# Quantised-activation transpose moved from the sync DMA queue to TensorE, with a PSUM bank freed by packing both down-projection outputs

A Trainium2 kernel in raw Bass, reviewed for correctness before it was run.

## The reference

~~~python
import numpy as np
import jax
import jax.numpy as jnp
def _softmax(x, axis=-1):
    return jax.nn.softmax(x, axis=axis)
def _gelu(x):
    return jax.nn.gelu(x, approximate=True)
def _silu(x):
    return jax.nn.silu(x)
def _sigmoid(x):
    return jax.nn.sigmoid(x)
def _layernorm(x, axis=-1, eps=1e-05):
    m = jnp.mean(x, axis=axis, keepdims=True)
    v = jnp.var(x, axis=axis, keepdims=True)
    return (x - m) / jnp.sqrt(v + eps)
def _scatter_add(tgt, idx, src, axis=0):
    return tgt.at[idx].add(src)
def _segment_sum(src, seg, n):
    return jax.ops.segment_sum(src, seg, n)
kernel_name = 'mk_cond_seq_d1_seqx_r4_0b3fc7'
def setup_inputs(seed: int=0):
    np.random.seed(seed)
    _w = jnp.asarray
    def _rec_inputs():
        import jax
        import jax.numpy as jnp
        _rk = jax.random.key(seed)
        x = -0.0003929 + 0.9999 * jax.random.normal(jax.random.fold_in(_rk, 1), (128, 64, 256), jnp.float32)
        _lenS = 64 - jax.random.randint(jax.random.fold_in(_rk, 7), (128,), 0, max(1, 64 // 4) + 1, jnp.int32)
        _lenS2 = 64 - jax.random.randint(jax.random.fold_in(_rk, 8), (128,), 0, max(1, 64 // 4) + 1, jnp.int32)
        cond_256 = -0.0209273 + 1.04763 * jax.random.normal(jax.random.fold_in(_rk, 11), (128, 64), jnp.float32)
        return (x, cond_256)
    x, cond_256 = _rec_inputs()
    def _L0_cond_setup():
        import jax, jax.numpy as jnp
        import numpy as np
        EPS = 1e-06
        def act_quant(x):
            scale = 127.0 / jnp.clip(jnp.max(jnp.abs(x), axis=-1, keepdims=True), 1e-05, None)
            return jnp.clip(jnp.round(x * scale), -128.0, 127.0) / scale
        def weight_quant(w):
            scale = 1.0 / jnp.clip(jnp.mean(jnp.abs(w)), 1e-05, None)
            return jnp.clip(jnp.round(w * scale), -1.0, 1.0) / scale
        key = jax.random.key(seed)
        k0, k1, k2, k3, k4 = jax.random.split(key, 5)
        B, S, D, FF, C = (4, 1024, 256, 1024, 64)
        return {'x': jax.random.normal(k0, (B, S, D), jnp.float32), 'cond': jax.random.normal(k1, (B, C), jnp.float32), 'norm_w': jax.random.normal(k2, (D, C), jnp.float32) * 0.02, 'up_w': jax.random.normal(k3, (2 * FF, D), jnp.float32) * 0.02, 'down_w': jax.random.normal(k4, (D, FF), jnp.float32) * 0.02}
    _L0_cond_all = _L0_cond_setup()
    _L0_cond_in = {k: v for k, v in _L0_cond_all.items() if k in ('norm_w', 'up_w', 'down_w')}
    del _L0_cond_all
    return {'x': x, 'cond_256': cond_256, 'L0_cond_norm_w': _L0_cond_in['norm_w'], 'L0_cond_up_w': _L0_cond_in['up_w'], 'L0_cond_down_w': _L0_cond_in['down_w']}
def reference(x, cond_256, L0_cond_norm_w, L0_cond_up_w, L0_cond_down_w):
    import jax
    import jax.numpy as jnp
    def _L0_cond_ref(x, cond, norm_w, up_w, down_w):
        import jax, jax.numpy as jnp
        import numpy as np
        EPS = 1e-06
        def act_quant(x):
            scale = 127.0 / jnp.clip(jnp.max(jnp.abs(x), axis=-1, keepdims=True), 1e-05, None)
            return jnp.clip(jnp.round(x * scale), -128.0, 127.0) / scale
        def weight_quant(w):
            scale = 1.0 / jnp.clip(jnp.mean(jnp.abs(w)), 1e-05, None)
            return jnp.clip(jnp.round(w * scale), -1.0, 1.0) / scale
        scale = cond @ norm_w.T + 1.0
        ms = jnp.mean(x * x, axis=-1, keepdims=True)
        h = x * (scale[:, None, :] * jax.lax.rsqrt(ms + EPS))
        u = h @ up_w.T
        val, gate = jnp.split(u, 2, axis=-1)
        h = val * jax.nn.gelu(gate, approximate=False)
        hq = h + jax.lax.stop_gradient(act_quant(h) - h)
        wq = down_w + jax.lax.stop_gradient(weight_quant(down_w) - down_w)
        y = hq @ wq.T
        return y + x
    x = _L0_cond_ref(x, cond_256, L0_cond_norm_w, L0_cond_up_w, L0_cond_down_w)
    return x
_drawn_inputs = setup_inputs
def setup_inputs(seed=0):
    import zlib
    import numpy as np
    out = dict(_drawn_inputs(seed))
    spreads = {}
    factors = {'cond_256': 8.0, 'L0_cond_norm_w': 8.0}
    for name, (base, spread) in spreads.items():
        noise = np.random.default_rng([zlib.crc32(name.encode()), seed]).standard_normal(out[name].shape)
        drawn = base * np.exp(spread * noise) if base else spread * noise
        out[name] = jnp.asarray(drawn.astype(out[name].dtype))
    for name, factor in factors.items():
        out[name] = (out[name] * factor).astype(out[name].dtype)
    return out
~~~

## The kernel before

This version passed the check below.

~~~python
import concourse.bass as bass
from concourse import mybir
from contextlib import ExitStack
def cond_bitlinear_ffn(nc: bass.Bass, x, condT, norm_wT, up_wT, down_wT, out):
    fp32, fp16, bf16 = mybir.dt.float32, mybir.dt.float16, mybir.dt.bfloat16
    int16, int32 = mybir.dt.int16, mybir.dt.int32
    ALU, ACT, AX = mybir.AluOpType, mybir.ActivationFunctionType, mybir.AxisListType
    P = 128
    B, S, D = x.shape
    C = condT.shape[0]
    FF = down_wT.shape[0]
    KD = D // P
    NF = FF // P
    NG = 4
    TOK = NG * P
    NT = B * S // TOK
    G = NT * NG
    BT = TOK // S
    SP_B = P // BT
    CW = 512
    NJ = FF // CW
    VAL, GATE = 0, 1
    AHEAD = 2
    HS, QS, US = 3, 3, 3
    EPS = 1e-6
    QMIN = 1e-5
    TINY = 1e-30
    W_TOP, H_TOP = 2.0 ** 14, 2.0 ** 10
    EXP_BITS = 0x7F800000
    x_tiles = x.rearrange("b s d -> (b s) d").rearrange("(t p n) d -> t p (n d)", p=P, n=NG)
    out_tiles = out.rearrange("b s d -> (b s) d").rearrange("(t p n) d -> t p (n d)", p=P, n=NG)
    scale_dram = nc.dram_tensor("scale_dram", [B, D], fp32).ap()
    ctx = ExitStack()
    with ctx:
        def sb(name, shape, dt):
            return ctx.enter_context(nc.sbuf_tensor(name, shape, dt))
        def pb(name, shape, dt=fp32):
            return ctx.enter_context(nc.psum_tensor(name, shape, dt))
        def sem(name):
            return ctx.enter_context(nc.semaphore(name))
        ident = sb("ident", [P, P], fp32)
        ones = sb("ones", [P, P], fp32)
        half_neg = sb("half_neg", [P, NG], fp32)
        eps = sb("eps", [P, NG], fp32)
        table = sb("table", [P, 1], fp32)
        cond_sb = sb("cond_sb", [C, B], fp32)
        norm_sb = sb("norm_sb", [C, D], fp32)
        cond_rep = sb("cond_rep", [C, BT, SP_B], fp32)
        scale_nat = sb("scale_nat", [P, D], fp32)
        scale_tok = sb("scale_tok", [P, 2, D], fp32)
        smax = sb("smax", [P, 1], fp32)
        wmax = sb("wmax", [P, NJ, KD, 2], fp32)
        top = sb("top", [1, 1 + 2 * NJ], fp32)
        top_low = sb("top_low", [1, 1 + 2 * NJ], fp32)
        top_pow = sb("top_pow", [1, 1 + 2 * NJ], fp32)
        power = sb("power", [P, 1 + 2 * NJ], fp32)
        recip = sb("recip", [P, 1 + 2 * NJ], fp32)
        comp = sb("comp", [P, NJ, 2], fp32)
        w_in = sb("w_in", [P, NJ, KD, 2, CW], fp32)
        w_hi = sb("w_hi", [P, NJ, KD, 2, CW], fp16)
        w_lo = sb("w_lo", [P, NJ, KD, 2, CW], fp16)
        dw = sb("dw", [P, NF, D], fp32)
        dw_abs = sb("dw_abs", [P, NF, D], bf16)
        dw_int = sb("dw_int", [P, NF, D], int16)
        dw_q = sb("dw_q", [P, NF, D], bf16)
        dsum = sb("dsum", [P, 1], fp32)
        dmean = sb("dmean", [P, 1], fp32)
        drec = sb("drec", [P, 1], fp32)
        dmean127 = sb("dmean127", [P, 1], fp32)
        x_sb = sb("x_sb", [P, 4, NG, D], fp32)
        squares_out = sb("squares_out", [P, 2, NG, D], fp32)
        msq = sb("msq", [P, 2, NG], fp32)
        msq_eps = sb("msq_eps", [P, 2, NG], fp32)
        rms = sb("rms", [P, 2, NG], fp32)
        rms_s = sb("rms_s", [P, 2, NG], fp32)
        h = sb("h", [P, 2, D], fp32)
        h_hl = sb("h_hl", [P, 2, 2, D], fp16)
        hT = sb("hT", [P, HS, 2, KD, P], fp16)
        gel = sb("gel", [P, US, CW], fp32)
        act_h = sb("act_h", [P, 2, NJ, CW], fp32)
        tmax = sb("tmax", [P, 2], fp32)
        tclip = sb("tclip", [P, 2], fp32)
        trec = sb("trec", [P, 2], fp32)
        deq = sb("deq", [P, 8], fp32)
        q_int = sb("q_int", [P, 2, FF], int16)
        q_bf = sb("q_bf", [P, 2, FF], bf16)
        qT = sb("qT", [P, QS, NF, P], bf16)
        y_sc = sb("y_sc", [P, 2, D], fp32)
        y_out = sb("y_out", [P, 2, NG, D], fp32)
        ps_gate = [pb(f"ps_gate{i}", [P, CW]) for i in range(US)]
        ps_val = [pb(f"ps_val{i}", [P, CW]) for i in range(US)]
        ps_y = [pb(f"ps_y{i}", [P, CW]) for i in range(2)]
        ps_awake, ps_row, ps_col = ps_gate[0], ps_gate[2], ps_val[2]
        cond_loaded = sem("cond_loaded")
        w_loaded = [[sem(f"w_loaded{j}{k}") for k in range(KD)] for j in range(NJ)]
        dw_loaded = sem("dw_loaded")
        x_loaded = [sem(f"x_loaded{i}") for i in range(4)]
        scale_stored = sem("scale_stored")
        scale_loaded = [sem(f"scale_loaded{i}") for i in range(2)]
        hT_loaded = [sem(f"hT_loaded{i}") for i in range(HS)]
        qT_loaded = [sem(f"qT_loaded{i}") for i in range(QS)]
        y_stored = [sem(f"y_stored{i}") for i in range(2)]
        const_ready = sem("const_ready")
        rms_step = sem("rms_step")
        rms_ready = sem("rms_ready")
        lo_ready = sem("lo_ready")
        y_summed = sem("y_summed")
        setup_step = sem("setup_step")
        rep_ready = sem("rep_ready")
        scale_ready = sem("scale_ready")
        scale0_ready = sem("scale0_ready")
        wmax_ready = sem("wmax_ready")
        smax_ready = sem("smax_ready")
        top_ready = sem("top_ready")
        recip_ready = sem("recip_ready")
        comp_ready = sem("comp_ready")
        wlo_ready = sem("wlo_ready")
        drec_ready = sem("drec_ready")
        dw_ready = sem("dw_ready")
        rms_s_ready = sem("rms_s_ready")
        hmul_ready = sem("hmul_ready")
        h_ready = sem("h_ready")
        tmax_ready = sem("tmax_ready")
        tclip_ready = sem("tclip_ready")
        trec_ready = sem("trec_ready")
        deq_ready = sem("deq_ready")
        qint_ready = sem("qint_ready")
        q_ready = sem("q_ready")
        table_ready = sem("table_ready")
        msq_ready = sem("msq_ready")
        whi_ready = sem("whi_ready")
        hi_ready = sem("hi_ready")
        gelu_ready = sem("gelu_ready")
        dsum_ready = sem("dsum_ready")
        dwint_ready = sem("dwint_ready")
        y_scaled = sem("y_scaled")
        cond_ready = sem("cond_ready")
        row_ready = sem("row_ready")
        spread_ready = sem("spread_ready")
        dtotal_ready = sem("dtotal_ready")
        gate_ready = sem("gate_ready")
        val_ready = sem("val_ready")
        y_ready = sem("y_ready")
        block = ctx.enter_context(nc.Block())
        @block.sync
        def _(sp):
            def load_x(t):
                if t >= 4:
                    sp.wait_ge(y_summed, NG * (t - 3))
                sp.dma_start(x_sb[:, t % 4, :, :].rearrange("p n d -> p (n d)"), x_tiles[t, :, :])\
                    .then_inc(x_loaded[t % 4], 16)
            def load_scale(t):
                if t == 1:
                    sp.wait_ge(scale_stored, 16)
                if t >= 2:
                    sp.wait_ge(hmul_ready, NG * (t - 1))
                rows = scale_dram[BT * t:BT * (t + 1), :].unsqueeze(1).broadcast_to([BT, SP_B, D])
                sp.dma_start(scale_tok[:, t % 2, :], rows).then_inc(scale_loaded[t % 2], 16)
            def turn_h(g):
                sp.wait_ge(lo_ready, g + 1)
                if g >= HS:
                    sp.wait_ge(val_ready, NJ * (g - HS + 1))
                sp.dma_start_transpose(out=hT[:, g % HS, :, :, :].rearrange("p s k t -> p (s k) t"),
                                       in_=h_hl[:, g % 2, :, :].rearrange("p s d -> p (s d)"))\
                    .then_inc(hT_loaded[g % HS], 16)
            def turn_q(g):
                sp.wait_ge(q_ready, g + 1)
                if g >= QS:
                    sp.wait_ge(y_ready, g - QS + 1)
                sp.dma_start_transpose(out=qT[:, g % QS, :, :], in_=q_bf[:, g % 2, :])\
                    .then_inc(qT_loaded[g % QS], 16)
            def store(t):
                sp.wait_ge(y_summed, NG * (t + 1))
                sp.dma_start(out_tiles[t, :, :], y_out[:, t % 2, :, :].rearrange("p n d -> p (n d)"))\
                    .then_inc(y_stored[t % 2], 16)
            sp.dma_start(cond_sb[:, :], condT).then_inc(cond_loaded, 16)
            sp.dma_start(norm_sb[:, :], norm_wT).then_inc(cond_loaded, 16)
            for j in range(NJ):
                for k in range(KD):
                    sp.dma_start(w_in[:, j, k, :, :], up_wT[:, j, k, :, :]).then_inc(w_loaded[j][k], 16)
            sp.wait_ge(scale_ready, 1)
            sp.dma_start(scale_dram, scale_nat[:, :]).then_inc(scale_stored, 16)
            load_x(1)
            turn_h(0)
            turn_h(1)
            sp.dma_start(dw[:, :, :], down_wT.rearrange("(f p) d -> p f d", p=P)).then_inc(dw_loaded, 16)
            load_scale(1)
            load_x(2)
            load_x(3)
            for g in range(G):
                t, n = g // NG, g % NG
                if g + AHEAD < G:
                    turn_h(g + AHEAD)
                if g >= 1:
                    turn_q(g - 1)
                if n == 2 and t + 2 < NT:
                    load_scale(t + 2)
                if n == 3 and t >= 1:
                    store(t - 1)
                    if t + 3 < NT:
                        load_x(t + 3)
            turn_q(G - 1)
            for n in range(NG):
                sp.wait_ge(y_summed, NG * (NT - 1) + n + 1)
                sp.dma_start(out_tiles[NT - 1, :, n * D:(n + 1) * D], y_out[:, (NT - 1) % 2, n, :])\
                    .then_inc(y_stored[(NT - 1) % 2], 16)
            sp.wait_ge(y_stored[0], 16 * (NT // 2))
            sp.wait_ge(y_stored[1], 16 * (NT // 2 - 1 + NG))
        @block.gpsimd
        def _(pool):
            def rms_of(t):
                pool.wait_ge(msq_ready, t + 1)
                nc.gpsimd.tensor_tensor(msq_eps[:, t % 2, :], msq[:, t % 2, :], eps[:, :], ALU.add)\
                    .then_inc(rms_step, 1)
                pool.wait_ge(rms_step, t + 1)
                if t >= 2:
                    pool.wait_ge(rms_s_ready, t - 1)
                nc.gpsimd.tensor_tensor(rms[:, t % 2, :], msq_eps[:, t % 2, :], half_neg[:, :], ALU.pow)\
                    .then_inc(rms_ready, 1)
            def low_part(g):
                pool.wait_ge(hi_ready, g + 1)
                nc.gpsimd.tensor_tensor(h_hl[:, g % 2, 1, :], h[:, g % 2, :], h_hl[:, g % 2, 0, :], ALU.subtract)\
                    .then_inc(lo_ready, 1)
            def sum_y(g):
                t, n = g // NG, g % NG
                if n == 0 and t >= 2:
                    pool.wait_ge(y_stored[t % 2], 16 * (t // 2))
                pool.wait_ge(y_scaled, g + 1)
                nc.gpsimd.tensor_tensor(y_out[:, t % 2, n, :], y_sc[:, g % 2, :], x_sb[:, t % 4, n, :], ALU.add)\
                    .then_inc(y_summed, 1)
            nc.gpsimd.memset(half_neg[:, :], -0.5).then_inc(const_ready, 1)
            nc.gpsimd.memset(eps[:, :], EPS).then_inc(const_ready, 1)
            nc.gpsimd.memset(ident[:, :], 0.0).then_inc(const_ready, 1)
            nc.gpsimd.memset(ones[:, :], 1.0).then_inc(const_ready, 1)
            pool.wait_ge(const_ready, 4)
            nc.gpsimd.affine_select(out=ident[:, :], in_=ident[:, :], compare_op=ALU.not_equal, fill=1.0,
                                    base=0, pattern=[[-1, P]], channel_multiplier=1).then_inc(const_ready, 1)
            rms_of(0)
            low_part(0)
            low_part(1)
            for g in range(G + 3):
                if g + AHEAD < G:
                    low_part(g + AHEAD)
                if g >= 3:
                    sum_y(g - 3)
                if g % NG == 1 and g // NG + 1 < NT:
                    rms_of(g // NG + 1)
        @block.scalar
        def _(act):
            def square(t, n):
                if n == 0:
                    act.wait_ge(x_loaded[t % 4], 16 * (t // 4 + 1))
                    if t >= 2:
                        act.wait_ge(rms_ready, t - 1)
                return nc.scalar.activation(squares_out[:, t % 2, n, :], x_sb[:, t % 4, n, :], ACT.Square, scale=D ** -0.5,
                                            accum_out=msq[:, t % 2, n:n + 1])
            def high_part(g):
                act.wait_ge(hmul_ready, g + 1)
                if g >= 2:
                    act.wait_ge(hT_loaded[(g - 2) % HS], 16 * ((g - 2) // HS + 1))
                nc.scalar.copy(h_hl[:, g % 2, 0, :], h[:, g % 2, :]).then_inc(hi_ready, 1)
            def w_high(j):
                act.wait_ge(recip_ready, 2 + j)
                for s in (GATE, VAL):
                    col = 1 + 2 * j + s
                    nc.scalar.activation(w_hi[:, j, :, s, :], w_in[:, j, :, s, :], ACT.Copy,
                                         scale=recip[:, col:col + 1]).then_inc(whi_ready, 1)
            def gelu(u):
                j = u % NJ
                if u < NJ:
                    act.wait_ge(comp_ready, j + 1)
                if u >= US:
                    act.wait_ge(h_ready, u - US + 1)
                act.wait_ge(gate_ready, u + 1)
                nc.scalar.activation(gel[:, u % US, :], ps_gate[u % US][:, :], ACT.Gelu,
                                     scale=comp[:, j, GATE:GATE + 1]).then_inc(gelu_ready, 1)
            def scale_y(g):
                if g >= 2:
                    act.wait_ge(y_summed, g - 1)
                act.wait_ge(deq_ready, g + 1)
                act.wait_ge(y_ready, g + 1)
                nc.scalar.activation(y_sc[:, g % 2, :], ps_y[g % 2][:, 0:D], ACT.Copy,
                                     scale=deq[:, g % 8:g % 8 + 1]).then_inc(y_scaled, 1)
            nc.scalar.dma_start(x_sb[:, 0, :, :].rearrange("p n d -> p (n d)"), x_tiles[0, :, :])\
                .then_inc(x_loaded[0], 16)
            act.wait_ge(const_ready, 1)
            nc.scalar.activation(table[:, :], half_neg[:, 0:1], ACT.Gelu).then_inc(table_ready, 1)
            for n in range(NG):
                ins = square(0, n)
            ins.then_inc(msq_ready, 1)
            high_part(0)
            high_part(1)
            w_high(0)
            w_high(1)
            for g in range(G + 3):
                if 1 <= g <= G:
                    gelu(NJ * g - 1)
                if g + AHEAD < G:
                    high_part(g + AHEAD)
                if g >= 3:
                    scale_y(g - 3)
                if g == 1:
                    act.wait_ge(dw_loaded, 16)
                    nc.scalar.activation(dw_abs[:, :, :], dw[:, :, :], ACT.Abs, accum_out=dsum[:, :])\
                        .then_inc(dsum_ready, 1)
                if g == 2:
                    act.wait_ge(drec_ready, 1)
                    nc.scalar.activation(dw_int[:, :, :], dw[:, :, :], ACT.Copy, scale=drec[:, 0:1])\
                        .then_inc(dwint_ready, 1)
                t, n = g // NG + 1, g % NG
                if t < NT and n < 2:
                    square(t, 2 * n)
                    ins = square(t, 2 * n + 1)
                    if n == 1:
                        ins.then_inc(msq_ready, 1)
                if g < G:
                    gelu(NJ * g)
        @block.vector
        def _(dve):
            count = [0]
            def chain(ins):
                count[0] += 1
                ins.then_inc(setup_step, 1)
                dve.wait_ge(setup_step, count[0])
            def power_of_two(lo, hi, above):
                chain(nc.vector.tensor_scalar(top_low[:, lo:hi], top[:, lo:hi], TINY, 1.0 / above, ALU.max, ALU.mult))
                nc.vector.tensor_scalar(top_pow[:, lo:hi].bitcast(int32), top_low[:, lo:hi].bitcast(int32), EXP_BITS,
                                        None, ALU.bitwise_and).then_inc(top_ready, 1)
            def take_power(lo, hi, i):
                dve.wait_ge(spread_ready, i + 1)
                chain(nc.vector.tensor_copy(power[:, lo:hi], ps_col[:, lo:hi]))
                nc.vector.reciprocal(recip[:, lo:hi], power[:, lo:hi]).then_inc(recip_ready, 1)
            def scales():
                dve.wait_ge(cond_ready, 1)
                nc.vector.tensor_scalar(scale_nat[:, :], ps_y[0][:, 0:D], 1.0, None, ALU.add).then_inc(scale_ready, 1)
                dve.wait_ge(scale_ready, 1)
                nc.vector.tensor_reduce(smax[:, :], scale_nat[:, :], AX.X, ALU.max, apply_absolute_value=True)\
                    .then_inc(smax_ready, 1)
                nc.vector.tensor_scalar(scale_tok[:, 0, :], ps_y[1][:, 0:D], 1.0, None, ALU.add)\
                    .then_inc(scale0_ready, 1)
            def weight_max(j, k):
                dve.wait_ge(w_loaded[j][k], 16)
                nc.vector.tensor_reduce(wmax[:, j, k, :], w_in[:, j, k, :, :], AX.X, ALU.max,
                                        apply_absolute_value=True).then_inc(wmax_ready, 1)
            def weight_power(j):
                lo, hi = 1 + 2 * j, 3 + 2 * j
                dve.wait_ge(row_ready, 2 + j)
                chain(nc.vector.tensor_reduce(top[:, lo:hi],
                                              ps_row[0:1, :].rearrange("o (k s p) -> o s k p", k=KD, s=2),
                                              AX.XY, ALU.max))
                power_of_two(lo, hi, W_TOP)
                take_power(lo, hi, 1 + j)
            def weight_low(j):
                lo = 1 + 2 * j
                for i, s in enumerate((GATE, VAL)):
                    dve.wait_ge(whi_ready, 2 * j + i + 1)
                    nc.vector.scalar_tensor_tensor(w_lo[:, j, :, s, :], w_in[:, j, :, s, :],
                                                   recip[:, lo + s:lo + s + 1], w_hi[:, j, :, s, :],
                                                   ALU.mult, ALU.subtract).then_inc(wlo_ready, 1)
                dve.wait_ge(recip_ready, 2 + j)
                nc.vector.tensor_scalar(comp[:, j, :], power[:, lo:lo + 2], power[:, 0:1], None, ALU.mult)\
                    .then_inc(comp_ready, 1)
            def scale_rms(t):
                dve.wait_ge(rms_ready, t + 1)
                nc.vector.tensor_scalar(rms_s[:, t % 2, :], rms[:, t % 2, :], recip[:, 0:1], None, ALU.mult)\
                    .then_inc(rms_s_ready, 1)
            def scale_h(g):
                t, n = g // NG, g % NG
                if n == 0:
                    dve.wait_ge(rms_s_ready, t + 1)
                    dve.wait_ge(x_loaded[t % 4], 16 * (t // 4 + 1))
                    if t == 0:
                        dve.wait_ge(scale0_ready, 1)
                    else:
                        dve.wait_ge(scale_loaded[t % 2], 16 * ((t + 1) // 2 if t % 2 else t // 2))
                if g >= 2:
                    dve.wait_ge(lo_ready, g - 1)
                nc.vector.scalar_tensor_tensor(h[:, g % 2, :], x_sb[:, t % 4, n, :], rms_s[:, t % 2, n:n + 1],
                                               scale_tok[:, t % 2, :], ALU.mult, ALU.mult).then_inc(hmul_ready, 1)
            def combine(u):
                g, j = u // NJ, u % NJ
                if u < NJ:
                    dve.wait_ge(comp_ready, j + 1)
                dve.wait_ge(gelu_ready, u + 1)
                dve.wait_ge(val_ready, u + 1)
                nc.vector.scalar_tensor_tensor(act_h[:, g % 2, j, :], ps_val[u % US][:, :], comp[:, j, VAL:VAL + 1],
                                               gel[:, u % US, :], ALU.mult, ALU.mult).then_inc(h_ready, 1)
            def token_scale(g):
                i = g % 2
                dve.wait_ge(h_ready, NJ * (g + 1))
                nc.vector.tensor_reduce(tmax[:, i:i + 1], act_h[:, i, :, :], AX.XY, ALU.max,
                                        apply_absolute_value=True).then_inc(tmax_ready, 1)
                dve.wait_ge(tmax_ready, g + 1)
                nc.vector.tensor_scalar(tclip[:, i:i + 1], tmax[:, i:i + 1], QMIN, None, ALU.max)\
                    .then_inc(tclip_ready, 1)
                dve.wait_ge(tclip_ready, g + 1)
                nc.vector.reciprocal(trec[:, i:i + 1], tclip[:, i:i + 1]).then_inc(trec_ready, 1)
            def dequant_scale(g):
                if g >= 8:
                    dve.wait_ge(y_scaled, g - 7)
                nc.vector.tensor_scalar(deq[:, g % 8:g % 8 + 1], tclip[:, g % 2:g % 2 + 1], dmean127[:, 0:1], None,
                                        ALU.mult).then_inc(deq_ready, 1)
            def quantise(g):
                i = g % 2
                dve.wait_ge(trec_ready, g + 1)
                nc.vector.tensor_scalar(q_int[:, i, :], act_h[:, i, :, :].rearrange("p j c -> p (j c)"),
                                        trec[:, i:i + 1], 127.0, ALU.mult, ALU.mult).then_inc(qint_ready, 1)
                if g >= 2:
                    dve.wait_ge(qT_loaded[(g - 2) % QS], 16 * ((g - 2) // QS + 1))
                dve.wait_ge(qint_ready, g + 1)
                nc.vector.tensor_copy(q_bf[:, i, :], q_int[:, i, :]).then_inc(q_ready, 1)
            def down_weight_mean():
                dve.wait_ge(dtotal_ready, 1)
                chain(nc.vector.tensor_scalar(dmean[:, :], ps_y[1][:, 0:1], 1.0 / (D * FF), QMIN, ALU.mult, ALU.max))
                nc.vector.reciprocal(drec[:, :], dmean[:, :]).then_inc(drec_ready, 1)
                chain(nc.vector.tensor_scalar(dmean127[:, :], dmean[:, :], 1.0 / 127.0, None, ALU.mult))
            def ternary_down_weights():
                dve.wait_ge(dwint_ready, 1)
                nc.vector.tensor_scalar(dw_q[:, :, :], dw_int[:, :, :], 1.0, -1.0, ALU.min, ALU.max)\
                    .then_inc(dw_ready, 1)
            dve.wait_ge(cond_loaded, 32)
            nc.vector.tensor_copy(cond_rep[:, :, :], cond_sb[:, 0:BT].unsqueeze(2).broadcast_to([C, BT, SP_B]))\
                .then_inc(rep_ready, 1)
            scales()
            dve.wait_ge(row_ready, 1)
            chain(nc.vector.tensor_reduce(top[:, 0:1], ps_row[0:1, 0:P], AX.X, ALU.max))
            power_of_two(0, 1, H_TOP)
            take_power(0, 1, 0)
            weight_max(0, 0)
            dve.wait_ge(recip_ready, 1)
            scale_rms(0)
            scale_h(0)
            scale_h(1)
            weight_max(0, 1)
            weight_power(0)
            weight_max(1, 0)
            weight_low(0)
            weight_max(1, 1)
            weight_power(1)
            weight_low(1)
            for g in range(G + 1):
                if g + AHEAD < G:
                    if (g + AHEAD) % NG == 0:
                        scale_rms((g + AHEAD) // NG)
                    scale_h(g + AHEAD)
                if g >= 1:
                    combine(NJ * g - 1)
                    token_scale(g - 1)
                    if g == 2:
                        down_weight_mean()
                        dequant_scale(0)
                    if g >= 2:
                        dequant_scale(g - 1)
                    quantise(g - 1)
                if g < G:
                    combine(NJ * g)
                if g == 2:
                    ternary_down_weights()
        @block.tensor
        def _(pe):
            def keep_awake(n):
                for _ in range(n):
                    nc.tensor.transpose(ps_awake[:, 0:P], ident[:, :], ident[:, :])
            def rows_of(columns):
                for i, col in enumerate(columns):
                    ins = nc.tensor.transpose(ps_row[0:1, i * P:(i + 1) * P], col, ident[:, :])
                ins.then_inc(row_ready, 1)
            def spread(lo, hi, i):
                pe.wait_ge(top_ready, i + 1)
                nc.tensor.matmul(ps_col[:, lo:hi], ones[0:1, :], top_pow[:, lo:hi], start=True, stop=True)\
                    .then_inc(spread_ready, 1)
            def weight_rows(j):
                pe.wait_ge(wmax_ready, KD * (j + 1))
                rows_of([wmax[:, j, k, s:s + 1] for k in range(KD) for s in (VAL, GATE)])
                spread(1 + 2 * j, 3 + 2 * j, 1 + j)
            def project(bank, g, j, s):
                hs = hT[:, g % HS, :, :, :]
                for k in range(KD):
                    nc.tensor.matmul(bank[:, :], hs[:, 0, k, :], w_hi[:, j, k, s, :], start=(k == 0), stop=False)
                    if g == 0 and k == 0:
                        pe.wait_ge(wlo_ready, 2 * j + (1 if s == GATE else 2))
                    nc.tensor.matmul(bank[:, :], hs[:, 0, k, :], w_lo[:, j, k, s, :], start=False, stop=False)
                for k in range(KD):
                    ins = nc.tensor.matmul(bank[:, :], hs[:, 1, k, :], w_hi[:, j, k, s, :], start=False,
                                           stop=(k == KD - 1))
                return ins
            def unit(u):
                g, j = u // NJ, u % NJ
                if u >= US:
                    pe.wait_ge(gelu_ready, u - US + 1)
                if g == 0:
                    pe.wait_ge(whi_ready, 2 * j + 1)
                if j == 0:
                    pe.wait_ge(hT_loaded[g % HS], 16 * (g // HS + 1))
                project(ps_gate[u % US], g, j, GATE).then_inc(gate_ready, 1)
                if u >= US:
                    pe.wait_ge(h_ready, u - US + 1)
                if g == 0:
                    pe.wait_ge(whi_ready, 2 * j + 2)
                project(ps_val[u % US], g, j, VAL).then_inc(val_ready, 1)
            def down(g):
                if g == 0:
                    pe.wait_ge(dw_ready, 1)
                if g >= 2:
                    pe.wait_ge(y_scaled, g - 1)
                pe.wait_ge(qT_loaded[g % QS], 16 * (g // QS + 1))
                for f in range(NF):
                    ins = nc.tensor.matmul(ps_y[g % 2][:, 0:D], qT[:, g % QS, f, :], dw_q[:, f, :], start=(f == 0),
                                           stop=(f == NF - 1))
                ins.then_inc(y_ready, 1)
            pe.wait_ge(const_ready, 5)
            keep_awake(10)
            pe.wait_ge(cond_loaded, 32)
            nc.tensor.matmul(ps_y[0][:, 0:D], cond_sb[:, :], norm_sb[:, :], start=True, stop=True)
            pe.wait_ge(rep_ready, 1)
            nc.tensor.matmul(ps_y[1][:, 0:D], cond_rep[:, :, :].rearrange("c b s -> c (b s)"), norm_sb[:, :],
                             start=True, stop=True).then_inc(cond_ready, 1)
            keep_awake(4)
            pe.wait_ge(smax_ready, 1)
            rows_of([smax[:, :]])
            spread(0, 1, 0)
            keep_awake(16)
            weight_rows(0)
            keep_awake(16)
            weight_rows(1)
            for g in range(G + 2):
                if g < G:
                    for j in range(NJ):
                        unit(NJ * g + j)
                if g == 1:
                    pe.wait_ge(dsum_ready, 1)
                    nc.tensor.matmul(ps_y[1][:, 0:1], ones[:, :], dsum[:, :], start=True, stop=True)\
                        .then_inc(dtotal_ready, 1)
                if g >= 2:
                    down(g - 2)
def chunks_first(up_w):
    ff, k = 512, 128
    w = up_w.reshape(2, up_w.shape[0] // (2 * ff), ff, up_w.shape[1] // k, k)
    return w.transpose(4, 1, 3, 0, 2).copy()
def kernel(x, cond_256, L0_cond_norm_w, L0_cond_up_w, L0_cond_down_w):
    import numpy as _np
    import concourse.bacc as _bacc
    from concourse import mybir as _mybir
    from concourse.bass_utils import run_bass_kernel_spmd as _run
    nc = _bacc.Bacc("TRN2", target_bir_lowering=False, num_devices=1)
    laid_out = {
        "x": _np.ascontiguousarray(x),
        "condT": _np.ascontiguousarray(_np.asarray(cond_256).T),
        "norm_wT": _np.ascontiguousarray(_np.asarray(L0_cond_norm_w).T),
        "up_wT": chunks_first(_np.ascontiguousarray(L0_cond_up_w)),
        "down_wT": _np.ascontiguousarray(_np.asarray(L0_cond_down_w).T),
    }
    args = [nc.dram_tensor(name, a.shape, _mybir.dt.from_np(a.dtype), kind="ExternalInput").ap()
            for name, a in laid_out.items()]
    out = nc.dram_tensor("out", laid_out["x"].shape, _mybir.dt.float32, kind="ExternalOutput").ap()
    cond_bitlinear_ffn(nc, *args, out)
    r = _run(nc, [laid_out], core_ids=[0])
    return r.results[0]["out"]
~~~

## The change

The quantised activations `q_bf` are no longer transposed by DMA on the sync queue. TensorE transposes them in eight 128×128 bf16 blocks into a PSUM bank `ps_q`, and ScalarE copies that bank into `qT`. The two `ps_y` outputs become halves of one bank to make room, and `down` waits for the previous token group's evacuation before it writes. This removes a DMA round trip per group and leaves the sync queue only the `h` transposes, loads and stores.

~~~diff
--- before.py
+++ after.py
@@ -38,8 +38,9 @@
             return ctx.enter_context(nc.psum_tensor(name, shape, dt))
         def sem(name):
             return ctx.enter_context(nc.semaphore(name))
         ident = sb("ident", [P, P], fp32)
+        ident_bf = sb("ident_bf", [P, P], bf16)
         ones = sb("ones", [P, P], fp32)
         half_neg = sb("half_neg", [P, NG], fp32)
         eps = sb("eps", [P, NG], fp32)
         table = sb("table", [P, 1], fp32)
@@ -88,20 +89,22 @@
         y_sc = sb("y_sc", [P, 2, D], fp32)
         y_out = sb("y_out", [P, 2, NG, D], fp32)
         ps_gate = [pb(f"ps_gate{i}", [P, CW]) for i in range(US)]
         ps_val = [pb(f"ps_val{i}", [P, CW]) for i in range(US)]
-        ps_y = [pb(f"ps_y{i}", [P, CW]) for i in range(2)]
+        ps_both = pb("ps_y", [P, 2, D])
+        ps_y = [ps_both[:, i, :] for i in range(2)]
+        ps_q = pb("ps_q", [P, NF, P], bf16)
         ps_awake, ps_row, ps_col = ps_gate[0], ps_gate[2], ps_val[2]
         cond_loaded = sem("cond_loaded")
         w_loaded = [[sem(f"w_loaded{j}{k}") for k in range(KD)] for j in range(NJ)]
         dw_loaded = sem("dw_loaded")
         x_loaded = [sem(f"x_loaded{i}") for i in range(4)]
         scale_stored = sem("scale_stored")
         scale_loaded = [sem(f"scale_loaded{i}") for i in range(2)]
         hT_loaded = [sem(f"hT_loaded{i}") for i in range(HS)]
-        qT_loaded = [sem(f"qT_loaded{i}") for i in range(QS)]
         y_stored = [sem(f"y_stored{i}") for i in range(2)]
         const_ready = sem("const_ready")
+        identb_ready = sem("identb_ready")
         rms_step = sem("rms_step")
         rms_ready = sem("rms_ready")
         lo_ready = sem("lo_ready")
         y_summed = sem("y_summed")
@@ -140,8 +143,10 @@
         dtotal_ready = sem("dtotal_ready")
         gate_ready = sem("gate_ready")
         val_ready = sem("val_ready")
         y_ready = sem("y_ready")
+        qturned = sem("qturned")
+        qT_ready = sem("qT_ready")
         block = ctx.enter_context(nc.Block())
         @block.sync
         def _(sp):
             def load_x(t):
@@ -162,14 +167,8 @@
                     sp.wait_ge(val_ready, NJ * (g - HS + 1))
                 sp.dma_start_transpose(out=hT[:, g % HS, :, :, :].rearrange("p s k t -> p (s k) t"),
                                        in_=h_hl[:, g % 2, :, :].rearrange("p s d -> p (s d)"))\
                     .then_inc(hT_loaded[g % HS], 16)
-            def turn_q(g):
-                sp.wait_ge(q_ready, g + 1)
-                if g >= QS:
-                    sp.wait_ge(y_ready, g - QS + 1)
-                sp.dma_start_transpose(out=qT[:, g % QS, :, :], in_=q_bf[:, g % 2, :])\
-                    .then_inc(qT_loaded[g % QS], 16)
             def store(t):
                 sp.wait_ge(y_summed, NG * (t + 1))
                 sp.dma_start(out_tiles[t, :, :], y_out[:, t % 2, :, :].rearrange("p n d -> p (n d)"))\
                     .then_inc(y_stored[t % 2], 16)
@@ -190,17 +189,14 @@
             for g in range(G):
                 t, n = g // NG, g % NG
                 if g + AHEAD < G:
                     turn_h(g + AHEAD)
-                if g >= 1:
-                    turn_q(g - 1)
                 if n == 2 and t + 2 < NT:
                     load_scale(t + 2)
                 if n == 3 and t >= 1:
                     store(t - 1)
                     if t + 3 < NT:
                         load_x(t + 3)
-            turn_q(G - 1)
             for n in range(NG):
                 sp.wait_ge(y_summed, NG * (NT - 1) + n + 1)
                 sp.dma_start(out_tiles[NT - 1, :, n * D:(n + 1) * D], y_out[:, (NT - 1) % 2, n, :])\
                     .then_inc(y_stored[(NT - 1) % 2], 16)
@@ -234,8 +230,10 @@
             nc.gpsimd.memset(ones[:, :], 1.0).then_inc(const_ready, 1)
             pool.wait_ge(const_ready, 4)
             nc.gpsimd.affine_select(out=ident[:, :], in_=ident[:, :], compare_op=ALU.not_equal, fill=1.0,
                                     base=0, pattern=[[-1, P]], channel_multiplier=1).then_inc(const_ready, 1)
+            pool.wait_ge(const_ready, 5)
+            nc.gpsimd.tensor_copy(ident_bf[:, :], ident[:, :]).then_inc(identb_ready, 1)
             rms_of(0)
             low_part(0)
             low_part(1)
             for g in range(G + 3):
@@ -273,14 +271,19 @@
                     act.wait_ge(h_ready, u - US + 1)
                 act.wait_ge(gate_ready, u + 1)
                 nc.scalar.activation(gel[:, u % US, :], ps_gate[u % US][:, :], ACT.Gelu,
                                      scale=comp[:, j, GATE:GATE + 1]).then_inc(gelu_ready, 1)
+            def take_q(g):
+                act.wait_ge(qturned, g + 1)
+                if g >= QS:
+                    act.wait_ge(y_ready, g - QS + 1)
+                nc.scalar.copy(qT[:, g % QS, :, :], ps_q[:, :, :]).then_inc(qT_ready, 1)
             def scale_y(g):
                 if g >= 2:
                     act.wait_ge(y_summed, g - 1)
                 act.wait_ge(deq_ready, g + 1)
                 act.wait_ge(y_ready, g + 1)
-                nc.scalar.activation(y_sc[:, g % 2, :], ps_y[g % 2][:, 0:D], ACT.Copy,
+                nc.scalar.activation(y_sc[:, g % 2, :], ps_y[g % 2], ACT.Copy,
                                      scale=deq[:, g % 8:g % 8 + 1]).then_inc(y_scaled, 1)
             nc.scalar.dma_start(x_sb[:, 0, :, :].rearrange("p n d -> p (n d)"), x_tiles[0, :, :])\
                 .then_inc(x_loaded[0], 16)
             act.wait_ge(const_ready, 1)
@@ -296,8 +299,10 @@
                 if 1 <= g <= G:
                     gelu(NJ * g - 1)
                 if g + AHEAD < G:
                     high_part(g + AHEAD)
+                if 2 <= g <= G + 1:
+                    take_q(g - 2)
                 if g >= 3:
                     scale_y(g - 3)
                 if g == 1:
                     act.wait_ge(dw_loaded, 16)
@@ -331,13 +336,13 @@
                 chain(nc.vector.tensor_copy(power[:, lo:hi], ps_col[:, lo:hi]))
                 nc.vector.reciprocal(recip[:, lo:hi], power[:, lo:hi]).then_inc(recip_ready, 1)
             def scales():
                 dve.wait_ge(cond_ready, 1)
-                nc.vector.tensor_scalar(scale_nat[:, :], ps_y[0][:, 0:D], 1.0, None, ALU.add).then_inc(scale_ready, 1)
+                nc.vector.tensor_scalar(scale_nat[:, :], ps_y[0], 1.0, None, ALU.add).then_inc(scale_ready, 1)
                 dve.wait_ge(scale_ready, 1)
                 nc.vector.tensor_reduce(smax[:, :], scale_nat[:, :], AX.X, ALU.max, apply_absolute_value=True)\
                     .then_inc(smax_ready, 1)
-                nc.vector.tensor_scalar(scale_tok[:, 0, :], ps_y[1][:, 0:D], 1.0, None, ALU.add)\
+                nc.vector.tensor_scalar(scale_tok[:, 0, :], ps_y[1], 1.0, None, ALU.add)\
                     .then_inc(scale0_ready, 1)
             def weight_max(j, k):
                 dve.wait_ge(w_loaded[j][k], 16)
                 nc.vector.tensor_reduce(wmax[:, j, k, :], w_in[:, j, k, :, :], AX.X, ALU.max,
@@ -405,9 +410,9 @@
                 dve.wait_ge(trec_ready, g + 1)
                 nc.vector.tensor_scalar(q_int[:, i, :], act_h[:, i, :, :].rearrange("p j c -> p (j c)"),
                                         trec[:, i:i + 1], 127.0, ALU.mult, ALU.mult).then_inc(qint_ready, 1)
                 if g >= 2:
-                    dve.wait_ge(qT_loaded[(g - 2) % QS], 16 * ((g - 2) // QS + 1))
+                    dve.wait_ge(qturned, g - 1)
                 dve.wait_ge(qint_ready, g + 1)
                 nc.vector.tensor_copy(q_bf[:, i, :], q_int[:, i, :]).then_inc(q_ready, 1)
             def down_weight_mean():
                 dve.wait_ge(dtotal_ready, 1)
@@ -497,24 +502,33 @@
                     pe.wait_ge(h_ready, u - US + 1)
                 if g == 0:
                     pe.wait_ge(whi_ready, 2 * j + 2)
                 project(ps_val[u % US], g, j, VAL).then_inc(val_ready, 1)
+            def turn_q(g):
+                if g == 0:
+                    pe.wait_ge(identb_ready, 1)
+                if g >= 1:
+                    pe.wait_ge(qT_ready, g)
+                pe.wait_ge(q_ready, g + 1)
+                for f in range(NF):
+                    ins = nc.tensor.transpose(ps_q[:, f, :], q_bf[:, g % 2, f * P:(f + 1) * P], ident_bf[:, :])
+                ins.then_inc(qturned, 1)
             def down(g):
                 if g == 0:
                     pe.wait_ge(dw_ready, 1)
-                if g >= 2:
-                    pe.wait_ge(y_scaled, g - 1)
-                pe.wait_ge(qT_loaded[g % QS], 16 * (g // QS + 1))
+                if g >= 1:
+                    pe.wait_ge(y_scaled, g)
+                pe.wait_ge(qT_ready, g + 1)
                 for f in range(NF):
-                    ins = nc.tensor.matmul(ps_y[g % 2][:, 0:D], qT[:, g % QS, f, :], dw_q[:, f, :], start=(f == 0),
+                    ins = nc.tensor.matmul(ps_y[g % 2], qT[:, g % QS, f, :], dw_q[:, f, :], start=(f == 0),
                                            stop=(f == NF - 1))
                 ins.then_inc(y_ready, 1)
             pe.wait_ge(const_ready, 5)
             keep_awake(10)
             pe.wait_ge(cond_loaded, 32)
-            nc.tensor.matmul(ps_y[0][:, 0:D], cond_sb[:, :], norm_sb[:, :], start=True, stop=True)
+            nc.tensor.matmul(ps_y[0], cond_sb[:, :], norm_sb[:, :], start=True, stop=True)
             pe.wait_ge(rep_ready, 1)
-            nc.tensor.matmul(ps_y[1][:, 0:D], cond_rep[:, :, :].rearrange("c b s -> c (b s)"), norm_sb[:, :],
+            nc.tensor.matmul(ps_y[1], cond_rep[:, :, :].rearrange("c b s -> c (b s)"), norm_sb[:, :],
                              start=True, stop=True).then_inc(cond_ready, 1)
             keep_awake(4)
             pe.wait_ge(smax_ready, 1)
             rows_of([smax[:, :]])
@@ -530,8 +544,10 @@
                 if g == 1:
                     pe.wait_ge(dsum_ready, 1)
                     nc.tensor.matmul(ps_y[1][:, 0:1], ones[:, :], dsum[:, :], start=True, stop=True)\
                         .then_inc(dtotal_ready, 1)
+                if 1 <= g <= G:
+                    turn_q(g - 1)
                 if g >= 2:
                     down(g - 2)
 def chunks_first(up_w):
     ff, k = 512, 128
~~~

## The check

The check is the build for the chip, then a run in the instruction-level simulator with its race detector on. The run must end, and the outputs must be finite and agree with the reference within bounds. The ways it can end:

A. it passes
B. a data race: two accesses to the same memory (SBUF, PSUM or DRAM) that nothing orders, a PSUM bank conflict among them
C. a semaphore race: a wait that different increments can meet, or an increment or clear that is not ordered with a wait and can change what the wait sees
D. deadlock or hang: instructions wait on each other for ever, whether the build finds the cycle, the simulator stops, or the run times out
E. NaN or inf turns up in an output or on the way
F. wrong values: finite, but they differ from the reference by more than the check allows
G. a read of memory that was never written or still holds another tile's data, or an access out of bounds
H. the build refuses the kernel: no space, an operand or instruction that the hardware rules do not allow, or a check of the builder such as low-precision accumulation
I. the chip stops the program with an error

## The review, before the run

Sizes used: G = 64 token groups, NT = 16, NF = 8, NJ = 2, HS = QS = US = 3.

**PSUM space.** Three gate banks and three val banks, plus `ps_both` (2·256·4 = 2048 bytes) and `ps_q` (8·128·2 = 2048 bytes), make exactly eight banks. No matmul output crosses a bank.

**Shared `ps_y` bank.** This is the riskiest edit, because TensorE writing one half while ScalarE reads the other is now a bank conflict.
- `down(g)` waits `pe.wait_ge(y_scaled, g)`, so `scale_y(g-1)` has finished reading. `scale_y(g)` waits `y_ready >= g+1`. The bank has one user at a time.
- In setup, both conditioning matmuls precede `cond_ready`, and VectorE reads either half only after it. The second matmul's `start=True` clears bits, not data (the Trainium skill, "PSUM — Partial Sum Buffer"), so the first half survives.
- The `dtotal` matmul at g = 1 follows units that needed `hT`. That chain runs back through `hmul_ready` to `scale0_ready`, so VectorE's setup reads are over.
- VectorE's read of `dtotal` precedes `drec_ready`, then `dwint_ready`, then `dw_ready`. `down(0)` waits for `dw_ready`.

**`ps_q`.** `turn_q(g)` waits `qT_ready >= g`, so `take_q(g-1)` has read the bank. `take_q(g)` waits `qturned >= g+1`, which is incremented on the last of eight in-order transposes.

**`q_bf`, two slots.** `quantise(g)` waits `qturned >= g-1`, so `turn_q(g-2)` has read the slot. `turn_q(g)` waits `q_ready >= g+1`.

**`qT`, three slots.** `take_q(g)` waits `y_ready >= g-2`, so `down(g-3)` is done. `down(g)` waits `qT_ready >= g+1`.

**`ident_bf`.** The pool waits `const_ready >= 5` before copying, and TensorE waits `identb_ready` in `turn_q(0)`.

**Deadlock.** TensorE now waits on ScalarE in the middle of an iteration.
- TensorE trip k runs units 2k and 2k+1, `turn_q(k-1)`, then `down(k-2)`.
- ScalarE trip k runs `gelu(2k-1)`, `high_part(k+2)`, `take_q(k-2)`, `scale_y(k-3)`, and later `gelu(2k)`.
- `turn_q(k-1)` needs `take_q(k-2)` from ScalarE trip k. That needs only `turn_q(k-2)` from TensorE trip k-1, and `gelu(2k-1)` ahead of it needs unit 2k-1, also trip k-1.
- `down(k-2)` needs `scale_y(k-3)`, which needs `down(k-3)` from trip k-1.
- `turn_q(k-1)` also needs `quantise(k-1)` in VectorE trip k. That needs `gelu(2k-1)` and `qturned >= k-2`, both earlier. No cycle exists.
- At trip 2, `take_q(0)` precedes the `drec_ready` wait. The `dtotal` matmul was issued in TensorE trip 1, so the wait can be met.

**Tail counts.** `turn_q` runs 0..63 in trips 1..64, `take_q` 0..63 in trips 2..65, `down` 0..63 in trips 2..65 and `scale_y` 0..63 in trips 3..66. The final waits (`qT_ready >= 64`, `y_scaled >= 63`) are reachable. `y_stored` still ends at 128 and 176.

**Semaphores.** `qturned`, `qT_ready` and `identb_ready` each have one incrementing engine. No remaining line names `qT_loaded`. On the sync queue, `turn_h`, `load_scale`, `store` and `load_x` carry their own waits and did not rely on `turn_q` to hold them back. For `hT_loaded`, a later transpose into a slot is issued after `lo_ready`, which follows the older waits in ScalarE order.

**Layout and dtype.** `ps_q[p, f, t] = q_bf[t, f*128+p]` is the layout the DMA produced, and it matches `dw_q[p, f, d]`. A bf16 transpose writes its input dtype. Runs of 128 starting on 256-byte offsets keep every 2-byte pair in an aligned word, as the same skill page requires. ScalarE may read bf16 from PSUM and writes SBUF here. Integers up to 127 are exact in bf16, so the numerics are unchanged.

**Builder.** `ps_y[i]` is now an access pattern. `ps_y[1][:, 0:1]` slices it, as the kernel already does with `x_tiles`. `ident_bf` adds 256 bytes per partition, with SBUF well under its limit.

Least trust goes to the shared `ps_y` bank, then to the bf16 PSUM tile, whose transpose form is new to this kernel. Both close on the lines quoted.

Chances: A 91%, B 3%, C 1%, D 1%, E 0.5%, F 1%, G 0.5%, H 1.5%, I 0.5%.

Forecast: A

## The result

The version passed the check. It also gave the right result on a Trainium2 chip.

## An earlier try

An earlier version of this change failed with a data race:

~~~text
PsumBankConflict: PSUM bank conflict (core 0): PE WRITE(ps_y) and the earlier Activation READ(ps_y) both use PSUM bank 6, partitions 0-31, and nothing orders them: the earlier instruction is Activation instruction #31 and engine PE is only synchronized with Activation instructions through #30. Two engines may not access one 2048-byte PSUM bank within the same 32-partition quadrant at the same time, reads included and whether or not their bytes overlap (here partitions 0-127 on Activation and 0-127 on PE): the bank is one single-ported RAM per partition and the hardware does not arbitrate. On trn2 the NEFF runs to completion and NRT reports TRAINIUM_NC_ERROR_TYPE_PSUM_COLLISION (NRT_EXEC_COMPLETED_WITH_ERR, code 1004), a colliding read can return corrupted data and a colliding Activation or DVE write is mostly dropped; measured for every pairing of a PE write, an Activation read or write and a DVE read or write in one block, clean across quadrants and across banks. Order the two with a semaphore wait, or put them on different banks. (neuron-cc's scheduler fences such pairs, in a pass concourse does not run; Tile serializes the accesses to each PSUM bank.)
[cut]
~~~

From that version to this one:

~~~diff
--- before.py
+++ after.py
@@ -515,8 +515,8 @@
             def down(g):
                 if g == 0:
                     pe.wait_ge(dw_ready, 1)
-                if g >= 2:
-                    pe.wait_ge(y_scaled, g - 1)
+                if g >= 1:
+                    pe.wait_ge(y_scaled, g)
                 pe.wait_ge(qT_ready, g + 1)
                 for f in range(NF):
                     ins = nc.tensor.matmul(ps_y[g % 2], qT[:, g % QS, f, :], dw_q[:, f, :], start=(f == 0),
~~~

## Why

**The shared bank.** `ps_both = pb("ps_y", [P, 2, D])` takes 2·256·4 = 2048 bytes, so both halves lie in one PSUM bank. The message of the earlier try applies the rule to bank and quadrant, whether or not the bytes overlap. TensorE writing one half while ScalarE reads the other is therefore a conflict.

The earlier try kept the wait that suited two banks:

`if g >= 2:` / `pe.wait_ge(y_scaled, g - 1)`

That orders `down(g)` after `scale_y(g-2)`, the last reader of the same half. It says nothing about `scale_y(g-1)`, the reader of the other half.

The new wait on `qT_ready` stops one instruction short. In ScalarE trip g+2, `take_q(g)` comes directly before `scale_y(g-1)`. `pe.wait_ge(qT_ready, g + 1)` reaches only the first of the two, which fits the message: synchronised through #30, conflicting with #31.

The numbers can be counted from one, with ScalarE's first DMA included:
- setup is 1–12;
- trip 0 is 13–16;
- trip 1 is 17–22;
- trip 2 is 23–27;
- trip 3 begins with `gelu(5)`, `high_part(5)`, `take_q(1)`, `scale_y(0)`, which are 28–31.

On that count the pair is `down(1)` against `scale_y(0)`. The numbering rule is not printed, but the neighbouring positions of the two instructions do not depend on it.

The fix is `if g >= 1:` with `pe.wait_ge(y_scaled, g)`. Now `scale_y(g-1)` has finished before `down(g)` writes either half, and `act.wait_ge(y_ready, g + 1)` orders the other direction. Changing only the count and leaving `if g >= 2:` would still leave `down(1)` without this wait (not run).

**The same bank outside the loop.** The `dtotal` matmul writes `ps_y[1][:, 0:1]` and VectorE reads it in `down_weight_mean`. `down(0)` now writes that bank too. `pe.wait_ge(dw_ready, 1)` covers it, because `dw_ready` follows `dwint_ready`, which follows `drec_ready`, which follows the read.

The two conditioning matmuls both precede `cond_ready`, and VectorE reads only after it. The Trainium skill page "PSUM — Partial Sum Buffer" says a first matmul clears written-bits over the bank and leaves the data. No accumulation group is open when the next one starts here, so neither half loses a partial sum.

**`ps_q`, one bank and no second buffer.** `pe.wait_ge(qT_ready, g)` in `turn_q(g)` puts the transposes after `take_q(g-1)`. `act.wait_ge(qturned, g + 1)` puts the copy after the last of eight transposes. Waiting for one group fewer would repeat the earlier conflict on this bank (not run).

**`q_bf` and `qT`.** `dve.wait_ge(qturned, g - 1)` protects the two `q_bf` slots. `act.wait_ge(y_ready, g - QS + 1)` protects the three `qT` slots.

**No cycle.** In TensorE's trip k, `turn_q(k-1)` comes before `down(k-2)`. It waits for `take_q(k-2)` in ScalarE's trip k, which sits behind `gelu(2k-1)` and `high_part(k+2)`. `gelu(2k-1)` needs a unit of TensorE's trip k-1. `high_part(k+2)` needs `scale_h(k+2)`, at the head of VectorE's trip k (behind `scale_rms` in one trip of four), and the `h` transpose of group k, issued two trips earlier on the sync queue.

**Values.** `ps_q[p, f, t]` holds `q_bf[t, f*128+p]`, as `dw_q[:, f, :]` expects, and integers up to 127 are exact in bf16.

**What is not settled.** The earlier message is cut, so other reports may have followed it. Nothing shown gives the kernel's speed before or after.

## On a chip

A simulator pass leaves open whether real timing and the real bf16 transpose into PSUM behave as modelled, but here a run on a Trainium2 chip also gave the right result. A right result on one chip does not by itself show that every bank access is ordered; that rests on the waits in the code and the race detector's pass.

## The review in hindsight

The forecast was right. The deciding step was the one on the riskiest edit: "`down(g)` waits `pe.wait_ge(y_scaled, g)`, so `scale_y(g-1)` has finished reading." It treated the two halves as one bank with one user at a time, and the earlier try failed where that wait was one short. It also carried the bank view into setup and the `dtotal` read, where `dw_ready` now has to protect `down(0)`.

One step was thinner than it reads. The deadlock section says of `take_q(k-2)`: "That needs only `turn_q(k-2)` from TensorE trip k-1, and `gelu(2k-1)` ahead of it". The review's own list has `high_part(k+2)` ahead of it as well, and its waits on `hmul_ready` and `hT_loaded` were not followed. `take_q(k-2)` also has its own `y_ready` wait, which leads back to `down(k-5)`. The `high_part` waits lead to the head of VectorE's trip k and to an `h` transpose issued earlier, so the conclusion stands.

## What to carry to other kernels

When two PSUM tensors are packed into one bank within the same 32-partition quadrants, recount every wait by bank: the writer of one half must wait for another engine's last read of the other half, including in the early trips where the old guard skipped the wait. Check the other direction too: a read of one half against the writes, and against another engine's reads, of the other half. A new semaphore between the same two engines may stop one instruction short of the reader that matters, so place both instructions in the engine's queue before counting on it. Check setup code that borrows the same bank in the same way.
